# Conditioned transformer layer with split-precision attention and a gated feed-forward

A Trainium2 kernel in raw Bass, and a series of changes to it. Each change is traced through the code, then its result is given.

The kernel runs one transformer layer in stages: conditioning vectors, normalised and rotated queries, keys and values, attention, output projection, and a gated feed-forward done in two halves. Stage B, the attention, walks 32 units (eight head groups times four query blocks) as four loop trips of eight unrolled units. For each unit the tensor engine forms scores, the scalar engine writes their exponentials into the eight-slot ring `pt`, and the tensor engine multiplies each tile by `vg` into `ps_o`. Pool sums the sixteen tiles into `acc` for the denominators, partly with accumulating DMAs whose landings count on `pair_in`, and partly with adds counted on `pool_added`. The sync stream loads queries, keys, values and row maxima and stores the results, and counting semaphores with initial credits order all streams.

## The inputs

The reference program's inputs, by name, type and shape:

~~~text
x: float32 [2, 2048, 512]
cond_1024: float32 [2, 512]
L0_cond_g1: float32 [512]
L0_cond_g2: float32 [512]
L0_cond_w_qkv: float32 [512, 1536]
L0_cond_b_qkv: float32 [1536]
L0_cond_w_ao: float32 [512, 512]
L0_cond_b_ao: float32 [512]
L0_cond_w_fc: float32 [512, 4096]
L0_cond_b_fc: float32 [4096]
L0_cond_w_fo: float32 [2048, 512]
L0_cond_b_fo: float32 [512]
L0_cond_w_t1: float32 [512, 1024]
L0_cond_b_t1: float32 [1024]
L0_cond_w_t2: float32 [512, 2048]
L0_cond_b_t2: float32 [2048]
~~~

## The kernel

This version passes the check below. Parts that the changes do not touch are left out, as marked.

~~~python
from contextlib import ExitStack
import concourse.bass as bass
from concourse import mybir
F32 = mybir.dt.float32
F32R = mybir.dt.float32r
ALU = mybir.AluOpType
ACT = mybir.ActivationFunctionType
AX = mybir.AxisListType
NB, T, D, H = 2, 2048, 512, 16
HD = D // H
F = 4 * D
P = 128
KT = D // P
TB = 512
SUB = TB // P
NJ = T // TB
GH = P // HD
NG = NB * H // GH
NK = T // P
UNITS = NG * NJ
EPS = 1.1920928955078125e-07
SCALE = 1.0 / HD ** 0.5
C_BT1, C_BT2, C_G1, C_G2, C_BQK, C_COND, C_BFC = 0, 8, 24, 28, 32, 40, 48
C_ALL = C_BFC + 2 * F // P
A1, B1, A2, B2 = range(4)
def f32(ap):
    return ap.bitcast(F32)
class Memory:
    def __init__(self, nc, stack, stage):
        self.nc, self.stack, self.stage = nc, stack, stage
    def sb(self, name, shape, dt=F32):
        return self.stack.enter_context(self.nc.sbuf_tensor(f"{self.stage}_{name}", shape, dt))
    def ps(self, name, banks):
        return self.stack.enter_context(self.nc.psum_tensor(f"{self.stage}_{name}", [P, banks, 512], F32))
    def sem(self, name):
        return self.stack.enter_context(self.nc.semaphore(f"{self.stage}_{name}"))
def rms_newton(dve, ms, r, y, e, sqrt_done, n, own, base, rstd_ready):
# ... lines 38 to 43 left out
    dve.wait_ge(own, base + 3)
    dve.tensor_scalar(e[:], e[:], -0.5, 1.5, ALU.mult, ALU.add).then_inc(own, 1)
    dve.wait_ge(own, base + 4)
    dve.tensor_tensor(y[:], y[:], e[:], ALU.mult).then_inc(rstd_ready, 1)
def stage_p(nc, io, keep):
    with ExitStack() as stack:
# ... lines 50 to 68 left out
        def _(sp):
            for name, at, n in (("b_t1", C_BT1, 8), ("b_t2", C_BT2, 16), ("g1", C_G1, 4), ("g2", C_G2, 4),
                                ("b_fc", C_BFC, 32)):
                sp.dma_start(rows[at:at + n, :], io[name].rearrange("(m p) -> m p", p=P)).then_inc(rows_in, 16)
            sp.dma_start(rows[C_BQK:C_BQK + 8, :],
                         io["b_qkv"][0:2 * D].rearrange("(m p) -> m p", p=P)).then_inc(rows_in, 16)
            sp.dma_start(rows[C_COND:C_COND + 8, :],
                         io["cond"].rearrange("b (k p) -> (b k) p", p=P)).then_inc(rows_in, 16)
            sp.dma_start(wt1[:], io["w_t1"].rearrange("(k p) n -> p k n", p=P)).then_inc(wt1_in, 16)
            sp.dma_start(wt2[:], io["w_t2"].rearrange("(k p) n -> p k n", p=P)).then_inc(wt2_in, 16)
            sp.dma_start(keep["x"][:], io["x"][0, 0:TB].rearrange("(s p) c -> p s c", p=P)).then_inc(later_in, 16)
            sp.dma_start(keep["w_ao"][:], io["w_ao"].rearrange("(k p) n -> p k n", p=P)).then_inc(later_in, 16)
            sp.wait_ge(later_in, 32)
        @block.scalar
        def _(act):
            for k in range(KT):
                act.dma_start(wraw[:, k, :], io["w_qkv"][k * P:(k + 1) * P, :]).then_inc(w_in[k], 16)
            act.dma_start(keep["bv"][:], io["b_v"].rearrange("(o n) -> o n", o=1).broadcast_to([P, D])).then_inc(bc_in, 16)
            act.dma_start(keep["cos"][:], io["cos"]).then_inc(bc_in, 16)
            act.dma_start(keep["sin"][:], io["sin"]).then_inc(bc_in, 16)
            act.wait_ge(hb_ready, 1)
            act.activation(gate[:], hb[:, KT:2 * KT, :], ACT.Silu).then_inc(gate_ready, 1)
            act.wait_ge(bc_in, 48)
        @block.gpsimd
        def _(pool):
            pool.memset(ident[:], 0.0).then_inc(ident_done, 1)
            pool.wait_ge(ident_done, 1)
            pool.affine_select(out=ident[:], in_=ident[:], compare_op=ALU.not_equal, fill=1.0, base=0,
                               pattern=[[-1, P]], channel_multiplier=1).then_inc(ident_done, 1)
            pool.memset(ones[:], 1.0).then_inc(ident_done, 1)
        @block.tensor
        def _(pe):
            pe.wait_ge(ident_done, 3)
            pe.wait_ge(rows_in, 7 * 16)
            pe.transpose(ps[:, 0, 0:C_ALL], rows[:], ident[0:C_ALL, 0:C_ALL]).then_inc(rowsT, 1)
            pe.wait_ge(chan_ready, 1)
            pe.wait_ge(wt1_in, 16)
            cond = chan[:, C_COND:C_COND + 8].rearrange("p (b k) -> p k b", b=NB)
            for n in range(2 * KT):
                for k in range(KT):
                    last = pe.matmul(ps[:, 1, NB * n:NB * n + NB], wt1[:, k, n * P:(n + 1) * P], cond[:, k, :],
                                     start=k == 0, stop=k == KT - 1)
            last.then_inc(t1_done, 1)
            pe.wait_ge(zt_ready, 1)
            pe.wait_ge(wt2_in, 16)
            for n in range(4 * KT):
                for k in range(KT):
                    last = pe.matmul(ps[:, 0, 256 + NB * n:256 + NB * n + NB], wt2[:, k, n * P:(n + 1) * P],
                                     zt[:, k, :], start=k == 0, stop=k == KT - 1)
            last.then_inc(t2_done, 1)
        @block.vector
        def _(dve):
# ... lines 121 to 137 left out
            dve.tensor_tensor(hb[:], ps[:, 1, 0:2 * KT * NB].rearrange("p (n b) -> p n b", b=NB),
                              chan[:, C_BT1:C_BT1 + 8].unsqueeze(2).broadcast_to([P, 8, NB]), ALU.add).then_inc(hb_ready, 1)
            dve.wait_ge(gate_ready, 1)
            dve.tensor_tensor(zt[:], hb[:, 0:KT, :], gate[:], ALU.mult).then_inc(zt_ready, 1)
# ... lines 142 to 144 left out
            for b in range(NB):
                for shift, a, g in ((0, A1, C_G1), (2 * KT, A2, C_G2)):
                    link(dve.tensor_scalar(cond_ab[:, b, a, :], tp[:, shift + KT:shift + 2 * KT, b], 1.0, None, ALU.add))
                    link(dve.tensor_tensor(cond_ab[:, b, a, :], cond_ab[:, b, a, :], chan[:, g:g + KT], ALU.mult))
                    link(dve.tensor_copy(cond_ab[:, b, a + 1, :], tp[:, shift:shift + KT, b]))
def stage_a(nc, io, keep, scratch):
    with ExitStack() as stack:
# ... lines 152 to 174 left out
        NT = 2 * KT
        xv = io["x"].rearrange("b (j s p) c -> b j p s c", j=NJ, s=SUB)
        vv = scratch["v"].rearrange("(b g) p (j s) c -> b j s p g c", b=NB, j=NJ)
        block = stack.enter_context(nc.Block())
        def run(eng, body):
            with eng.Fori(0, NJ - 1) as it:
                for s in range(2):
                    body(it, s, True)
            for s in range(2):
                body(NJ - 1, s, s == 0)
        @block.sync
        def _(sp):
# ... lines 187 to 192 left out
            def body(it, s, more):
                blk = 2 * it + s
                for t in range(NT):
                    tile = NT * blk + t
                    sp.wait_ge(hi_ready, tile + 1)
                    sp.dma_start(scratch["qk_hi"][t // KT, s * KT + t % KT, :, bass.ds(it * TB, TB)], f32(q_hi[:, t % 2, :])).then_inc(stored[t % 2], 16)
                    sp.wait_ge(lo_ready, tile + 1 + 2)
                    sp.dma_start(scratch["qk_lo"][t // KT, s * KT + t % KT, :, bass.ds(it * TB, TB)], f32(q_lo[:, t % 2, :])).then_inc(stored[t % 2], 16)
                if more and not (isinstance(it, int) and s == 0):
                    sp.wait_ge(xn_done, SUB * (blk + 2))
                    sp.dma_start(x[:], xv[s, it + 1]).then_inc(x_in, 16)
                for i in range(SUB):
                    sp.wait_ge(v_ready, SUB * blk + i + 1 + 2)
                    sp.dma_start(vv[s, it, i], vsb[:, i % 2, :].rearrange("p (g c) -> p g c", g=KT)).then_inc(v_stored[i % 2], 16)
# ... lines 207 to 211 left out
        def _(act):
            act.sem_inc(q_ready, 4)
            act.sem_inc(hhi_done, 2)
            def squares(n):
                act.wait_ge(x_in, 16 * (n + 1))
                if not (isinstance(n, int) and n == 0):
                    act.wait_ge(xT_done, KT * n)
                for i in range(SUB):
# ... lines 220 to 240 left out
            def body(it, s, more):
                blk = 2 * it + s
                for t in range(NT):
                    tile = NT * blk + t
                    act.wait_ge(qk_ps, tile + 1)
                    act.wait_ge(qc_ready, tile + 1)
                    act.wait_ge(shuf_done, tile + 1)
                    act.activation(q[:, t % 2, :], ps_qk[:, t % 4, :], ACT.Identity,
                                   bias=chan[:, C_BQK + t:C_BQK + t + 1]).then_inc(q_ready, 1)
                    if t:
                        round_q(blk, t - 1)
                    if more:
                        if t == 2:
                            squares(blk + 1)
                        if t == 3:
                            roots(blk + 1)
                        if t == 4:
                            normalise(blk + 1)
                round_q(blk, NT - 1)
                if more:
                    for c in range(KT):
                        round_h(blk + 1, 1 - s, c)
# ... lines 263 to 269 left out
        def _(pool):
            pool.sem_inc(qc_ready, 2)
            def body(it, s, more):
                for t in range(NT):
                    tile = NT * (2 * it + s) + t
                    pool.wait_ge(q_ready, tile + 1 + 4)
                    pool.wait_ge(lo_ready, tile + 1)
                    pool.nop(nofuse=True)
                    pool.tensor_tensor(qc[:, t % 2, :], q[:, t % 2, :], cos[:, bass.ds(it * TB, TB)], ALU.mult).then_inc(qc_ready, 1)
            run(pool, body)
        @block.vector
        def _(dve):
# ... lines 282 to 287 left out
            def means(n):
                dve.wait_ge(ss_done, n + 1)
                dve.tensor_scalar(ms[:], ss[:], 1.0 / D, EPS, ALU.mult, ALU.add).then_inc(ms_ready, 1)
            def rstd(n):
                rms_newton(dve, ms, root, y, e, sqrt_done, n + 1, own, 4 * n, rstd_ready)
            def modulate(n, s, lo=0, hi=KT + 1):
                for c in range(lo, hi):
                    item = KT * n + c
                    if c < KT:
# ... lines 297 to 299 left out
                        dve.tensor_scalar(hf[:, c % 2, :], ps_t[:, c % 2, :], cond_ab[:, s, A1, c:c + 1],
                                          cond_ab[:, s, B1, c:c + 1], ALU.mult, ALU.add).then_inc(hf_ready, 1)
                    if c:
                        dve.wait_ge(hhi_done, item + 2)
# ... lines 304 to 309 left out
            def body(it, s, more):
# ... lines 311 to 315 left out
                for t in range(NT):
# ... lines 317 to 331 left out
                    dve.wait_ge(qc_ready, tile + 1 + 2)
                    dve.tensor_tensor(qc[:, t % 2, :], qc[:, t % 2, :], rot[:, t % 2, :], ALU.add).then_inc(qp_ready, 1)
                split_lo(NT - 1)
                if more:
                    modulate(blk + 1, 1 - s, 0, 2)
                for i in range(SUB):
                    if i == 2 and more:
                        modulate(blk + 1, 1 - s, 2)
                    dve.wait_ge(v_ps, SUB * blk + i + 1 + 4)
                    dve.wait_ge(v_stored[i % 2], 16 * (SUB // 2 * blk + i // 2 + 1))
                    dve.tensor_tensor(vsb[:, i % 2, :], ps_v[:, i % 2, :], bv[:], ALU.add).then_inc(v_ready, 1)
            run(dve, body)
        @block.tensor
        def _(pe):
            pe.sem_inc(v_ps, 4)
            def transposes(n, lo, hi, first=False):
                pe.wait_ge(xn_done, SUB * (n + 1))
                for c in range(lo, hi):
                    if not (first and c < 2):
                        pe.wait_ge(hf_ready, KT * n + c + 1)
                    for i in range(SUB):
                        last = pe.transpose(ps_t[:, c % 2, i * P:(i + 1) * P], xn[:, i, c * P:(c + 1) * P], ident[:])
                    last.then_inc(xT_done, 1)
            transposes(0, 0, KT, first=True)
            def body(it, s, more):
                blk = 2 * it + s
# ... lines 358 to 369 left out
                for i in range(SUB):
                    if i == 2 and more:
                        transposes(blk + 1, 2, KT)
                    pe.wait_ge(v_ready, SUB * blk + i + 1)
                    n = 0
                    for k in range(KT):
                        for w, h in ((w_hi, h_hi), (w_lo, h_hi), (w_hi, h_lo)):
                            last = pe.matmul(ps_v[:, i % 2, :], h[s][:, k, i * P:(i + 1) * P], w[:, k, 2 * D:3 * D],
                                             start=n == 0, stop=n == 3 * KT - 1)
                            n += 1
                    last.then_inc(v_ps, 1)
            run(pe, body)
PAIRS = NK // 2 - 1
ADDS = PAIRS + 1
RING = 8
LEAD = 2
EARLY = 4
def stage_b(nc, io, keep, scratch):
    with ExitStack() as stack:
        m = Memory(nc, stack, "b")
        ident, ones = keep["ident"], keep["ones"]
        KR, QR = 3 * HD, 3 * HD + 2
        ks = [m.sb(f"ks{i}", [QR, GH, T], F32R) for i in range(2)]
        qs = [m.sb(f"qs{i}", [QR, GH, TB], F32R) for i in range(4)]
        vg = [m.sb(f"vg{i}", [P, NK, P]) for i in range(2)]
        pt = m.sb("pt", [P, RING, GH, TB])
        acc = [m.sb(f"acc{i}", [P, GH, TB]) for i in range(2)]
        one_rows = pt[0:2, 0:T // TB].rearrange("p r h n -> p (r h n)")
        mpart = [m.sb(f"mpart{i}", [P, GH * SUB, 4]) for i in range(2)]
        mneg = m.sb("mneg", [P, GH * SUB])
# ... lines 400 to 403 left out
        ps_s, ps_m, ps_o, ps_d = m.ps("s", LEAD), m.ps("m", EARLY), m.ps("o", 1), m.ps("d", 1)
        k_in, v_in, m_in = ([m.sem(f"{n}{i}") for i in range(2)] for n in ("k_in", "v_in", "m_in"))
        q_in = [m.sem(f"q_in{i}") for i in range(4)]
        pair_in = [m.sem(f"pair_in{i}") for i in range(2)]
        names = ("ones_in", "st_done", "p_ready", "pv_done", "max_ps", "max_done", "mneg_ready", "mT_ps", "mhi_ready",
                 "mlo_ready", "o_init", "o_read", "d_ps", "d_read", "recip", "o_stored", "pool_added", "ones_ready",
                 "m_out", "d_out", "dcol_in", "r_out")
        (ones_in, st_done, p_ready, pv_done, max_ps, max_done, mneg_ready, mT_ps, mhi_ready,
         mlo_ready, o_init, o_read, d_ps, d_read, recip, o_stored, pool_added, ones_ready,
         m_out, d_out, dcol_in, r_out) = (m.sem(n) for n in names)
        ITEMS = GH * SUB * 4
        ORDER, TURN = "smsmmsms", 10
        PER = ITEMS // NK
        AHEAD = PER * (NK - TURN)
        assert ORDER.count("m") == PER and ORDER.count("s") == GH
        D_AT = 7
        def added(u, n):
            return ADDS * u + ADDS + (n + 3 if n < PAIRS - 1 else 2 + ADDS)
        STEPS = GH * NK
        assert ITEMS == STEPS
        qk_hi = scratch["qk_hi"].rearrange("k g (h d) n -> k g d h n", h=GH)
        qk_lo = scratch["qk_lo"].rearrange("k g (h d) n -> k g d h n", h=GH)
        block = stack.enter_context(nc.Block())
        def run(eng, body):
            with eng.Fori(0, UNITS // 8) as pair:
                for j in range(8):
                    body(8 * pair + j, pair, j)
        @block.sync
        def _(sp):
            sp.sem_inc(o_stored, 16)
            sp.sem_inc(d_out, 16)
            sp.sem_inc(r_out, 16 * GH)
            def load_keys(G, i, r, half):
                src = qk_hi if r != 1 else qk_lo
                heads = slice(GH // 2 * half, GH // 2 * (half + 1))
                sp.dma_start(f32(ks[i][r * HD:(r + 1) * HD, heads, :]), src[1, G][:, heads, :]).then_inc(k_in[i], 16)
            def load_values(G, i, half):
                part = slice(NK // 2 * half, NK // 2 * (half + 1))
                sp.dma_start(vg[i][:, part, :], scratch["v"][G][:, part, :]).then_inc(v_in[i], 16)
            def load_piece(j, G, i, step):
                piece = 3 * (j % 4) + step
                if piece < 6:
                    load_keys(G, i, piece // 2, piece % 2)
                elif piece < 8:
                    load_values(G, i, piece % 2)
            def load_queries(G, c, i):
                for r, src in enumerate((qk_hi, qk_hi, qk_lo)):
                    sp.dma_start(f32(qs[i][r * HD:(r + 1) * HD, :, :]), src[0, G, :, :, c * TB:(c + 1) * TB]).then_inc(q_in[i], 16)
            def load_maxima(n, i, qslot):
                for row, (src, ready, credit) in enumerate(((m_hi, mhi_ready, 0), (m_lo, mlo_ready, 1))):
                    sp.wait_ge(ready, n + 1 + credit)
                    sp.dma_start(scratch["m"][i, row].rearrange("(r p) -> r p", p=P), f32(src[:])).then_inc(m_out, 16)
                sp.wait_ge(m_out, 32 * (n + 1))
                sp.dma_start(f32(qs[qslot][KR:QR, :, :]).rearrange("r h n -> r (h n)"), scratch["m"][i]).then_inc(m_in[i], 16)
            def store_output(n, G, c):
                sp.wait_ge(o_read, n + 1)
                sp.dma_start(scratch["o"][G, :, c * TB:(c + 1) * TB], o_sb[:]).then_inc(o_stored, 16)
            def spread_denominators(n):
                sp.wait_ge(d_read, n + 2)
                sp.dma_start(scratch["d"], d_sb[0:P:HD, :]).then_inc(d_out, 16)
                sp.wait_ge(d_out, 16 * (n + 2))
                sp.wait_ge(r_out, 16 * GH * (n + 1))
                sp.dma_start(dcol[:], scratch["d"].rearrange("h (r c) -> (h r) c", r=HD)).then_inc(dcol_in, 16)
            def store_reciprocals(n, G, c):
                sp.wait_ge(recip, n + 1)
                dst = scratch["r"][G, :, c * TB:(c + 1) * TB].rearrange("h (r c) -> h r c", r=HD)
                for h in range(GH):
                    sp.dma_start(dst[h], dcol[h * HD:(h + 1) * HD, :]).then_inc(r_out, 16)
            load_queries(0, 0, 0)
            for half in range(2):
                for r in range(3):
                    load_keys(0, 0, r, half)
            for half in range(2):
                load_values(0, 0, half)
            sp.wait_ge(ones_ready, 1)
            for i in range(2):
                sp.dma_start(f32(ks[i][KR:QR, :, :]).rearrange("r h n -> r (h n)"), one_rows).then_inc(ones_in, 16)
            load_queries(0, 1, 1)
            load_maxima(0, 0, 0)
            def body(u, pair, j):
                sp.wait_ge(st_done, STEPS * (u + 1))
                load_queries((2 * pair + (j + 2) // 4) % NG, (j + 2) % 4, (j + 2) % 4)
                nG, ni = (2 * pair + j // 4 + 1) % NG, (j // 4 + 1) % 2
                G, c = (2 * pair + (j + 7) // 4 + NG - 2) % NG, (j + 3) % 4
                store_output(u, G, c)
                sp.wait_ge(pv_done, NK * u + RING - 1 + 3)
                load_piece(j, nG, ni, 0)
                sp.wait_ge(pv_done, NK * u + RING - 1 + 6)
                load_piece(j, nG, ni, 1)
                spread_denominators(u)
                load_maxima(u + 1, (j + 1) % 2, (j + 1) % 4)
                load_piece(j, nG, ni, 2)
                store_reciprocals(u, G, c)
            run(sp, body)
            store_output(UNITS, NG - 1, NJ - 1)
            spread_denominators(UNITS)
            store_reciprocals(UNITS, NG - 1, NJ - 1)
            sp.wait_ge(o_stored, 16 * (UNITS + 2))
            sp.wait_ge(r_out, 16 * GH * (UNITS + 2))
            sp.wait_ge(m_in[0], 16 * (UNITS // 2 + 1))
            for i in range(2):
                sp.wait_ge(q_in[i], 48 * (UNITS // 4 + 1))
            sp.wait_ge(k_in[0], 96 * (NG // 2 + 1))
            sp.wait_ge(v_in[0], 32 * (NG // 2 + 1))
        @block.scalar
        def _(act):
            act.sem_inc(p_ready, STEPS)
            act.sem_inc(d_read, 1)
            def read_products(u):
                act.wait_ge(pv_done, NK * u + RING - 1)
                act.wait_ge(o_stored, 16 * (u + 1))
                act.activation(o_sb[:], ps_o[:, 0, :], ACT.Copy).then_inc(o_read, 1)
            def read_denominators(u):
                act.wait_ge(d_ps, u + 1 + 1)
                act.wait_ge(d_out, 16 * (u + 1))
                act.activation(d_sb[:], ps_d[:, 0, :], ACT.Copy).then_inc(d_read, 1)
            def slot_free(u, kt, pair, j):
                act.wait_ge(pv_done, NK * u + kt + 1)
                old = (kt - RING) % NK
                if old >= 2 and old % 2 == 0:
                    g = PAIRS * (j if kt >= RING else j - 1) + old // 2 - 1
                    if g >= 0:
                        act.wait_ge(pair_in[g % 2], 16 * (PAIRS * 4 * pair + g // 2 + 1 + g % 2))
                    else:
                        act.wait_ge(pool_added, added(u - 1, old // 2 - 1))
                elif old >= 2:
                    act.wait_ge(pool_added, added(u if kt >= RING else u - 1, old // 2 - 1))
                else:
                    act.wait_ge(pool_added, ADDS * u + ADDS + 1)
            act.wait_ge(ones_ready, 3)
            act.wait_ge(o_init, 1)
            def body(u, pair, j):
                for kt in range(NK):
                    slot_free(u, kt, pair, j)
                    for h in range(GH):
                        i = GH * kt + h
                        act.wait_ge(st_done, STEPS * (u + 1) + i + 1)
                        act.activation(pt[:, kt % RING, h, :], ps_s[:, i % LEAD, :], ACT.Exp,
                                       scale=SCALE).then_inc(p_ready, 1)
                        if kt == 0 and h == LEAD - 1:
                            read_products(u)
                    if kt == D_AT + 1:
                        read_denominators(u)
            run(act, body)
            read_products(UNITS)
            read_denominators(UNITS)
        @block.gpsimd
        def _(pool):
            pool.memset(one_rows, 1.0).then_inc(ones_ready, 1)
            pool.memset(acc[1][:], 1.0).then_inc(ones_ready, 1)
            pool.wait_ge(ones_in, 32)
            pool.memset(pt[:, RING - 2:RING, :, :], 1.0).then_inc(ones_ready, 1)
            pool.wait_ge(ones_ready, 3)
            pool.dma_start(pt[:, RING - 1, :, :], pt[:, RING - 2, :, :], accum_op=ALU.add).then_inc(pair_in[1], 16)
            pool.sem_inc(pool_added, ADDS)
            def first_pair(u, slot):
                pool.wait_ge(p_ready, STEPS * (u + 1) + GH * 2)
                pool.wait_ge(d_ps, u + 1)
                pool.tensor_tensor(acc[slot][:], pt[:, 0, :, :], pt[:, 1, :, :], ALU.add).then_inc(pool_added, 1)
            def fold_pair(u, j, pair, n):
                kt = 2 * n + 3
                pool.wait_ge(pv_done, NK * u + RING - 1 + kt + 1)
                pool.nop(nofuse=True)
                pool.dma_start(pt[:, kt % RING, :, :], pt[:, (kt - 1) % RING, :, :], accum_op=ALU.add).then_inc(pair_in[(PAIRS * j + n) % 2], 16)
            def add_pair(u, j, pair, n, slot):
                g = PAIRS * j + n
                pool.wait_ge(pair_in[g % 2], 16 * (PAIRS * 4 * pair + g // 2 + 1 + g % 2))
                pool.wait_ge(pool_added, added(u, n) - 1)
                pool.tensor_tensor(acc[slot][:], acc[slot][:], pt[:, (2 * n + 3) % RING, :, :], ALU.add).then_inc(pool_added, 1)
            def body(u, pair, j):
                first_pair(u, j % 2)
                fold_pair(u, j, pair, 0)
                add_pair(u - 1, j - 1, pair, PAIRS - 1, (j + 1) % 2)
                for n in range(1, PAIRS):
                    fold_pair(u, j, pair, n)
                    add_pair(u, j, pair, n - 1, j % 2)
            run(pool, body)
            pool.sem_inc(pool_added, 1)
            add_pair(UNITS - 1, 7, UNITS // 8 - 1, PAIRS - 1, 1)
        @block.vector
        def _(dve):
            dve.sem_inc(max_done, ITEMS)
            dve.sem_inc(mlo_ready, 1)
            def maxima(n, slot, lo, hi):
                for i in range(lo, hi):
                    dve.wait_ge(max_ps, ITEMS * n + i + 1)
                    dve.tensor_reduce(mpart[slot][:, i // 4, i % 4:i % 4 + 1], ps_m[:, i % EARLY, :], AX.X, ALU.max).then_inc(max_done, 1)
            def finish_max(n, slot):
                dve.wait_ge(max_done, ITEMS * (n + 2))
                dve.tensor_reduce(mneg[:], mpart[slot][:], AX.X, ALU.max, negate=True).then_inc(mneg_ready, 1)
            def split_max(n):
                dve.wait_ge(mT_ps, n + 1)
# ... lines 596 to 605 left out
            maxima(1, 1, PER, AHEAD)
            def body(u, pair, j):
                at = AHEAD
                for kt in range(NK):
                    if kt == TURN:
                        finish_max(u + 1, (j + 1) % 2)
                        at = 0
                    ahead = 1 if kt < TURN else 2
                    maxima(u + ahead, (j + ahead) % 2, at, at + PER)
                    at += PER
                    if kt == TURN + 1:
                        split_max(u + 1)
                    if kt == NK - 2:
                        invert(u)
            run(dve, body)
            invert(UNITS)
        @block.tensor
        def _(pe):
            pe.sem_inc(pv_done, RING - 1)
            pe.sem_inc(d_ps, 1)
            pe.sem_inc(st_done, STEPS)
            def maxima(n, kslot, qslot, lo, hi):
                for i in range(lo, hi):
                    h, s, k = i // 16, i // 4 % 4, i % 4
                    pe.wait_ge(max_done, ITEMS * (n + 1) + i + 1 - EARLY)
                    pe.matmul(ps_m[:, i % EARLY, :], qs[qslot][0:KR, h, s * P:(s + 1) * P],
                              ks[kslot][0:KR, h, k * TB:(k + 1) * TB], start=True, stop=True).then_inc(max_ps, 1)
            def denominators(u, slot):
                pe.wait_ge(pool_added, added(u - 1, PAIRS - 1))
                pe.wait_ge(mlo_ready, u + 2)
                pe.wait_ge(d_read, u + 1)
                for h in range(GH):
                    last = pe.matmul(ps_d[h * HD:(h + 1) * HD, 0, :], ones[:, 0:HD], acc[slot][:, h, :], start=True, stop=True)
                last.then_inc(d_ps, 1)
            def operands(j, pair):
                pe.wait_ge(q_in[j % 4], 48 * (2 * pair + j // 4 + 1))
                pe.wait_ge(k_in[j // 4 % 2], 96 * (pair + j // 8 + 1))
            def turn_max(n):
                pe.wait_ge(mneg_ready, n + 1)
                pe.transpose(ps_d[0:GH * SUB, 0, 0:P], mneg[:], ident[:]).then_inc(mT_ps, 1)
            def scores(n, kslot, qslot, i):
                kt, h = i // GH, i % GH
                pe.wait_ge(p_ready, STEPS * (n + 1) + i + 1 - LEAD)
                pe.matmul(ps_s[:, i % LEAD, :], ks[kslot][0:QR, h, kt * P:(kt + 1) * P], qs[qslot][0:QR, h, :],
                          start=True, stop=True).then_inc(st_done, 1)
            for i in range(SUB):
                last = pe.matmul(ps_o[:, 0, i * P:(i + 1) * P], ones[:], ones[:], start=True, stop=True)
            last.then_inc(o_init, 1)
            operands(0, 0)
# ... lines 655 to 664 left out
            def body(u, pair, j):
                kslot, qslot = j // 4 % 2, j % 4
                nj = j + 1
                nk, nq = nj // 4 % 2, nj % 4
                at = AHEAD
                for kt in range(NK):
                    i = GH * kt + LEAD
                    if kt == TURN:
                        operands(j + 2, pair)
                        at = 0
                    for what in ORDER:
                        if what == "s":
                            if i == STEPS:
                                pe.wait_ge(m_in[nj % 2], 16 * (4 * pair + nj // 2 + 1))
                            if i < STEPS:
                                scores(u, kslot, qslot, i)
                            else:
                                scores(u + 1, nk, nq, i - STEPS)
                            i += 1
                        else:
                            if kt < TURN:
                                maxima(u + 1, nk, nq, at, at + 1)
                            else:
                                maxima(u + 2, (j + 2) // 4 % 2, (j + 2) % 4, at, at + 1)
                            at += 1
                    if kt == TURN:
                        pe.wait_ge(d_read, u + 2)
                        turn_max(u + 1)
                    if kt == 0:
                        pe.wait_ge(o_read, u + 1)
                        if j % 4 == 0:
                            pe.wait_ge(v_in[kslot], 32 * (pair + 1))
                    pe.wait_ge(p_ready, STEPS * (u + 1) + GH * (kt + 1))
                    for h in range(GH):
                        last = pe.matmul(ps_o[h * HD:(h + 1) * HD, 0, :], vg[kslot][:, kt, h * HD:(h + 1) * HD],
                                         pt[:, kt % RING, h, :], start=kt == 0, stop=kt == NK - 1)
                    last.then_inc(pv_done, 1)
                    if kt == D_AT:
                        denominators(u, (j + 1) % 2)
            run(pe, body)
            denominators(UNITS, 1)
def stage_c(nc, io, keep, scratch):
    with ExitStack() as stack:
        m = Memory(nc, stack, "c")
# ... lines 709 to 733 left out
        xv = io["x"].rearrange("b (j s p) c -> b j p s c", j=NJ, s=SUB)
        yv = scratch["y0"].rearrange("b (j s p) c -> b j p s c", j=NJ, s=SUB)
        block = stack.enter_context(nc.Block())
        @block.sync
        def _(sp):
            sp.sem_inc(y0_stored, 16)
            def load_outputs(it, s):
                src = scratch["o"].rearrange("(b g) p n -> b p g n", b=NB)
                sp.dma_start(o[s][:], src[s, :, :, bass.ds(it * TB, TB)]).then_inc(o_in[s], 16)
                inv = scratch["r"].rearrange("(b g) h n -> b h g n", b=NB)
                for h in range(GH):
                    sp.dma_start(r[s][h * HD:(h + 1) * HD, :, :],
                                 inv[s, h:h + 1, :, bass.ds(it * TB, TB)].broadcast_to([HD, KT, TB])).then_inc(o_in[s], 16)
            def body(it, s, more):
                blk = 2 * it + s
                if more:
                    sp.wait_ge(olo_ready, KT * (blk + 1))
                    load_outputs(it + 1, s)
                sp.wait_ge(y0_ready, SUB * (blk + 2))
                sp.dma_start(yv[s, it], y0[:]).then_inc(y0_stored, 16)
                if more:
                    sp.dma_start(x[s][:], xv[s, it + 1]).then_inc(x_in[s], 16)
# ... lines 756 to 765 left out
        def _(pool):
# ... lines 767 to 777 left out
            def add_bias(it, s):
                pool.wait_ge(x_in[s], 16 * (it + 1))
                for i in range(SUB):
                    pool.tensor_tensor(x[s][:, i, :], x[s][:, i, :], bao[:], ALU.add).then_inc(xb_ready, 1)
            def body(it, s, more):
                blk = 2 * it + s
                pool.wait_ge(x2_ready, SUB * (blk + 1) + 2 * SUB)
                pool.wait_ge(y0_stored, 16 * (blk + 1))
                for i in range(SUB):
                    pool.tensor_tensor(y0[:, i, :], x2[:, i, :], bfo[:], ALU.add).then_inc(y0_ready, 1)
                if more:
                    normalise(it + 1, s)
                    add_bias(it + 1, s)
# ... lines 791 to 801 left out
        def _(act):
# ... lines 803 to 812 left out
            def body(it, s, more):
# ... lines 814 to 824 left out
                for c in range(KT):
# ... lines 826 to 829 left out
                    act.wait_ge(hhi_done, item + 1 + 2)
                    act.dma_start(scratch["h_hi"][s * KT + c, :, bass.ds(it * TB, TB)], f32(h_hi[:, c % 2, :])).then_inc(h_stored[c % 2], 16)
                    act.wait_ge(h_ready, item + 1 + 2)
                    act.dma_start(scratch["h_lo"][s * KT + c, :, bass.ds(it * TB, TB)], f32(h_lo[:, c % 2, :])).then_inc(h_stored[c % 2], 16)
                if more:
                    round_outputs(it + 1, s)
# ... lines 836 to 847 left out
        def _(dve):
# ... lines 849 to 854 left out
            def residual(it, s):
                blk = 2 * it + s
                dve.wait_ge(xb_ready, SUB * (blk + 1))
                for i in range(SUB):
                    dve.wait_ge(ps_done, SUB * blk + i + 1 + 2 * SUB)
                    if i == 0:
                        dve.wait_ge(xn_done, SUB * (blk + 1))
                        dve.wait_ge(y0_ready, SUB * (blk + 1))
                    dve.tensor_tensor(x2[:, i, :], ps_y[:, i, :], x[s][:, i, :], ALU.add).then_inc(x2_ready, 1)
            def body(it, s, more):
                blk = 2 * it + s
                dve.wait_ge(ss_done, blk + 1)
                dve.tensor_scalar(ms[:], ss[:], 1.0 / D, EPS, ALU.mult, ALU.add).then_inc(ms_ready, 1)
                rms_newton(dve, ms, root, y, e, sqrt_done, blk + 1, own, 4 * blk, rstd_ready)
                if more:
                    residual(it + s, 1 - s)
                for c in range(KT + 1):
                    item = KT * blk + c
                    if c < KT:
                        dve.wait_ge(xT_done, item + 1 + KT)
                        dve.wait_ge(hhi_done, item + 1)
                        dve.wait_ge(h_ready, item + 1)
                        dve.tensor_scalar(hf[:, c % 2, :], ps_t[:, c, :], cond_ab[:, s, A2, c:c + 1],
                                          cond_ab[:, s, B2, c:c + 1], ALU.mult, ALU.add).then_inc(hf_ready, 1)
                    if c:
                        dve.wait_ge(hhi_done, item + 2)
                        dve.tensor_tensor(h_lo[:, (c - 1) % 2, :], hf[:, (c - 1) % 2, :], f32(h_hi[:, (c - 1) % 2, :]),
                                          ALU.subtract).then_inc(h_ready, 1)
# ... lines 883 to 905 left out
            def body(it, s, more):
                blk = 2 * it + s
                if more:
                    project(it + s, 1 - s)
                pe.wait_ge(xn_done, SUB * (blk + 2))
                for c in range(KT):
                    pe.wait_ge(hf_ready, KT * blk + c + 1)
                    for i in range(SUB):
                        last = pe.transpose(ps_t[:, c, i * P:(i + 1) * P], xn[:, i, c * P:(c + 1) * P], ident[:])
                    last.then_inc(xT_done, 1)
# ... lines 916 to 921 left out
def stage_d(nc, io, keep, scratch, out, half):
    with ExitStack() as stack:
        m = Memory(nc, stack, f"d{half}")
        NF = F // P // 2
        raw1 = m.sb("raw1", [P, 2, 2, KT, P])
# ... lines 927 to 942 left out
        GATE, VALUE = 1, 0
        block = stack.enter_context(nc.Block())
        def run(eng, body, split):
            for f in range(2):
                split(f)
            body(0, 0, split)
            body(0, 1, None)
            with eng.Fori(1, NJ) as it:
                for s in range(2):
                    body(it, s, None)
        @block.sync
        def _(sp):
# ... lines 955 to 960 left out
            def load_y(it, s):
                sp.wait_ge(y_stored[s], 16 * (it + 1))
                sp.dma_start(y[s][:], src[s, it]).then_inc(y_in[s], 16)
            def body(it, s, more):
                sp.wait_ge(y_done, SUB * (2 * it + s + 1) + SUB)
                sp.dma_start(dst[s, it], y[s][:]).then_inc(y_stored[s], 16)
                if more:
                    load_h(it + 1, s)
                    load_y(it + 1, s)
# ... lines 970 to 982 left out
        def _(pool):
            for f in range(NF):
                if f >= 2:
                    pool.wait_ge(w_ready, f - 1)
                for t in range(2):
                    pool.dma_start(raw1[:, f % 2, t], w_fc[t, half * NF + f]).then_inc(w_in[f % 2], 16)
                pool.dma_start(raw2[:, f % 2, :], io["w_fo"][(half * NF + f) * P:(half * NF + f + 1) * P, :]).then_inc(w_in[f % 2], 16)
        @block.scalar
        def _(act):
            act.sem_inc(sg_ready, 2)
            act.sem_inc(uhi_ready, 2)
            def split(f):
                act.wait_ge(w_in[f % 2], 48 * (f // 2 + 1))
                act.activation(w1_hi[:, f], raw1[:, f % 2], ACT.Copy)
                act.activation(w2_hi[:, f], raw2[:, f % 2], ACT.Copy).then_inc(whi_done, 1)
            def body(it, s, split):
                for f in range(NF):
                    n = NF * (2 * it + s) + f
                    act.wait_ge(g_ps, n + 1)
                    act.wait_ge(uf_ready, n + 1)
                    t = C_BFC + F // P + half * NF + f
                    act.activation(sg[:, f % 2, :], ps_g[:, f % 2, :], ACT.Silu, bias=chan[:, t:t + 1]).then_inc(sg_ready, 1)
                    act.wait_ge(uf_ready, n + 1 + 2)
                    act.wait_ge(fo_done, n + 1)
                    act.activation(u_hi[:, f % 2, :], uf[:, f % 2, :], ACT.Copy).then_inc(uhi_ready, 1)
                    if split and f + 2 < NF:
                        split(f + 2)
            run(act, body, split)
        @block.vector
        def _(dve):
# ... lines 1013 to 1019 left out
            def body(it, s, split):
                blk = 2 * it + s
                for f in range(NF):
                    n = NF * blk + f
                    dve.wait_ge(a_ps, n + 1)
                    dve.wait_ge(sg_ready, n + 1 + 2)
                    dve.wait_ge(uhi_ready, n + 1)
                    dve.wait_ge(ulo_ready, n + 1)
                    t = C_BFC + half * NF + f
                    dve.scalar_tensor_tensor(uf[:, f % 2, :], ps_a[:, f % 2, :], chan[:, t:t + 1], sg[:, f % 2, :],
                                             ALU.add, ALU.mult).then_inc(uf_ready, 1)
                    dve.wait_ge(uhi_ready, n + 1 + 2)
                    dve.tensor_tensor(u_lo[:, f % 2, :], uf[:, f % 2, :], f32(u_hi[:, f % 2, :]), ALU.subtract).then_inc(ulo_ready, 1)
                    if split and f + 2 < NF:
                        split(f + 2)
                dve.wait_ge(y_in[s], 16 * (it + 1))
                dve.wait_ge(fo_done, NF * (blk + 1) + 2)
                for i in range(SUB):
                    dve.tensor_tensor(y[s][:, i, :], y[s][:, i, :], ps_y[:, i, :], ALU.add).then_inc(y_done, 1)
            run(dve, body, split)
        @block.tensor
# ... lines 1041 to 1066 left out
            def body(it, s, more):
                for f in range(NF):
                    if f < NF - 1:
                        hidden(it, s, f + 1)
                    elif more:
                        hidden(it + s, 1 - s, 0)
                    project(it, s, f)
# ... lines 1074 to 1079 left out
def build(nc, io, out):
    scratch = {}
    for name, shape in (("qk_hi", (2, NG, P, T)), ("qk_lo", (2, NG, P, T)), ("v", (NG, P, NK, P)), ("o", (NG, P, T)),
                        ("h_hi", (NG, P, T)), ("h_lo", (NG, P, T)), ("y0", (NB, T, D)),
                        ("y1", (NB, T, D)), ("m", (2, 2, GH * TB)), ("d", (GH, TB)), ("r", (NG, GH, T))):
        scratch[name] = nc.dram_tensor(f"scratch_{name}", shape, F32, kind="Internal").ap()
# ... lines 1086 to 1103 left out
_INS = {"x": "x", "cond": "cond_1024"} | {
    n: f"L0_cond_{n}" for n in ("g1", "g2", "w_qkv", "b_qkv", "w_ao", "b_ao", "w_fc", "b_fc", "w_fo", "b_fo",
                                "w_t1", "b_t1", "w_t2", "b_t2")}
def _rotary_tables():
# ... lines 1108 to 1113 left out
    return (np.ascontiguousarray(np.tile(cos, (GH, 1)).astype(np.float32)),
            np.ascontiguousarray(np.tile(sin, (GH, 1)).astype(np.float32)))
def kernel(**inputs):
# ... lines 1117 to 1124 left out
    for name, a in arrays.items():
        io[name[3:]] = nc.dram_tensor(name, a.shape, mybir.dt.from_np(a.dtype), kind="ExternalInput").ap()
    io["b_v"] = io["b_qkv"][2 * D:3 * D]
    out = nc.dram_tensor("out", (NB, T, D), F32, kind="ExternalOutput").ap()
# ... lines 1129 to 1132 left out
~~~

## The check

Each version is built for the chip and then run in the instruction-level simulator with its race detector on. The run must end, and the outputs must be finite and agree with the reference within bounds. A version can fail by a data race (a PSUM bank conflict among them), a semaphore race, a deadlock, NaN or inf, wrong values, a read of memory that it has not written, or a refusal by the build. The simulator fills memory that was never written with NaN and refuses most reads of bytes that still belong to an earlier tile.

## Change 1, to the kernel above

~~~diff
--- before.py
+++ after.py
@@ -379,8 +379,8 @@
                             n += 1
                     last.then_inc(v_ps, 1)
             run(pe, body)
-PAIRS = NK // 2 - 1
-ADDS = PAIRS + 1
+PAIRS = NK // 2
+ADDS = PAIRS - 1
 RING = 8
 LEAD = 2
 EARLY = 4
@@ -418,7 +418,9 @@
         assert ORDER.count("m") == PER and ORDER.count("s") == GH
         D_AT = 7
         def added(u, n):
-            return ADDS * u + ADDS + (n + 3 if n < PAIRS - 1 else 2 + ADDS)
+            return ADDS * u + ADDS + (n + 1 if n < PAIRS - 1 else 1 + ADDS)
+        def landed(u, n):
+            return 16 * (PAIRS // 2 * u + n // 2 + 1 + n % 2)
         STEPS = GH * NK
         assert ITEMS == STEPS
         qk_hi = scratch["qk_hi"].rearrange("k g (h d) n -> k g d h n", h=GH)
@@ -520,16 +522,11 @@
             def slot_free(u, kt, pair, j):
                 act.wait_ge(pv_done, NK * u + kt + 1)
                 old = (kt - RING) % NK
-                if old >= 2 and old % 2 == 0:
-                    g = PAIRS * (j if kt >= RING else j - 1) + old // 2 - 1
-                    if g >= 0:
-                        act.wait_ge(pair_in[g % 2], 16 * (PAIRS * 4 * pair + g // 2 + 1 + g % 2))
-                    else:
-                        act.wait_ge(pool_added, added(u - 1, old // 2 - 1))
-                elif old >= 2:
-                    act.wait_ge(pool_added, added(u if kt >= RING else u - 1, old // 2 - 1))
+                v = u if kt >= RING else u - 1
+                if old % 2 == 0 and (kt >= RING or j):
+                    act.wait_ge(pair_in[old // 2 % 2], landed(v, old // 2))
                 else:
-                    act.wait_ge(pool_added, ADDS * u + ADDS + 1)
+                    act.wait_ge(pool_added, added(v, max(old // 2, 1)))
             act.wait_ge(ones_ready, 3)
             act.wait_ge(o_init, 1)
             def body(u, pair, j):
@@ -556,30 +553,30 @@
             pool.wait_ge(ones_ready, 3)
             pool.dma_start(pt[:, RING - 1, :, :], pt[:, RING - 2, :, :], accum_op=ALU.add).then_inc(pair_in[1], 16)
             pool.sem_inc(pool_added, ADDS)
-            def first_pair(u, slot):
-                pool.wait_ge(p_ready, STEPS * (u + 1) + GH * 2)
-                pool.wait_ge(d_ps, u + 1)
-                pool.tensor_tensor(acc[slot][:], pt[:, 0, :, :], pt[:, 1, :, :], ALU.add).then_inc(pool_added, 1)
-            def fold_pair(u, j, pair, n):
-                kt = 2 * n + 3
+            def fold_pair(u, n):
+                kt = 2 * n + 1
                 pool.wait_ge(pv_done, NK * u + RING - 1 + kt + 1)
                 pool.nop(nofuse=True)
-                pool.dma_start(pt[:, kt % RING, :, :], pt[:, (kt - 1) % RING, :, :], accum_op=ALU.add).then_inc(pair_in[(PAIRS * j + n) % 2], 16)
-            def add_pair(u, j, pair, n, slot):
-                g = PAIRS * j + n
-                pool.wait_ge(pair_in[g % 2], 16 * (PAIRS * 4 * pair + g // 2 + 1 + g % 2))
-                pool.wait_ge(pool_added, added(u, n) - 1)
-                pool.tensor_tensor(acc[slot][:], acc[slot][:], pt[:, (2 * n + 3) % RING, :, :], ALU.add).then_inc(pool_added, 1)
+                pool.dma_start(pt[:, kt % RING, :, :], pt[:, (kt - 1) % RING, :, :], accum_op=ALU.add).then_inc(pair_in[n % 2], 16)
+            def add_pair(u, n, slot):
+                pool.wait_ge(pair_in[n % 2], landed(u, n))
+                if n == 1:
+                    pool.wait_ge(d_ps, u + 1)
+                    first = pt[:, 1, :, :]
+                else:
+                    pool.wait_ge(pool_added, added(u, n) - 1)
+                    first = acc[slot][:]
+                pool.tensor_tensor(acc[slot][:], first, pt[:, (2 * n + 1) % RING, :, :], ALU.add).then_inc(pool_added, 1)
             def body(u, pair, j):
-                first_pair(u, j % 2)
-                fold_pair(u, j, pair, 0)
-                add_pair(u - 1, j - 1, pair, PAIRS - 1, (j + 1) % 2)
-                for n in range(1, PAIRS):
-                    fold_pair(u, j, pair, n)
-                    add_pair(u, j, pair, n - 1, j % 2)
+                fold_pair(u, 0)
+                add_pair(u - 1, PAIRS - 1, (j + 1) % 2)
+                fold_pair(u, 1)
+                pool.wait_ge(pair_in[0], landed(u, 0))
+                for n in range(2, PAIRS):
+                    fold_pair(u, n)
+                    add_pair(u, n - 1, j % 2)
             run(pool, body)
-            pool.sem_inc(pool_added, 1)
-            add_pair(UNITS - 1, 7, UNITS // 8 - 1, PAIRS - 1, 1)
+            add_pair(UNITS - 1, PAIRS - 1, 1)
         @block.vector
         def _(dve):
             dve.sem_inc(max_done, ITEMS)
~~~

The change folds all eight tile pairs of a unit by accumulating DMA, drops `first_pair`, and recounts `pair_in` and `pool_added` through `landed` and `added`. Two things are to be checked: whether each `landed` target is reached only when the named fold has landed, and whether `slot_free` lets a `pt` slot be rewritten only after its fold or add has finished with it.

`pair_in[0]` receives folds 0, 2, 4 and 6 of a unit and `pair_in[1]` folds 1, 3, 5 and 7, each 16, after one early landing on `pair_in[1]`. `landed` counts `4u + n // 2 + 1 + n % 2`, which is that number. `fold_pair(u, 2)` follows the wait for `landed(u, 0)`; each fold 3 to 7 follows the add that waited for the fold two before; the next unit's folds 0 and 1 follow the adds of folds 6 and 7. One semaphore never has two folds in flight, so each target names one landing.

An even tile is the source of fold `old // 2`, and `slot_free` waits for that landing, or, for tiles 0 to 7 where `j` is 0, for the add behind it. An odd tile holds a sum read by add `old // 2`, tile 1 by add 1, hence `max(old // 2, 1)`. Adds make `7u + 8` to `7u + 14`, as `added` says, and 7 + 7 * 32 = 231 meets the closing add. The tightest wait, tile 9, needs product 5, already reachable.

Verdict: it passes the check.

Result: the version passed the check.

## Change 2, to the kernel above

~~~diff
--- before.py
+++ after.py
@@ -503,8 +503,8 @@
             sp.wait_ge(m_in[0], 16 * (UNITS // 2 + 1))
             for i in range(2):
                 sp.wait_ge(q_in[i], 48 * (UNITS // 4 + 1))
-            sp.wait_ge(k_in[0], 96 * (NG // 2 + 1))
-            sp.wait_ge(v_in[0], 32 * (NG // 2 + 1))
+            sp.wait_ge(k_in[0], 48 * (NG // 2 + 1))
+            sp.wait_ge(v_in[0], 16 * (NG // 2 + 1))
         @block.scalar
         def _(act):
             act.sem_inc(p_ready, STEPS)
@@ -517,16 +517,10 @@
                 act.wait_ge(d_ps, u + 1 + 1)
                 act.wait_ge(d_out, 16 * (u + 1))
                 act.activation(d_sb[:], ps_d[:, 0, :], ACT.Copy).then_inc(d_read, 1)
-            def slot_free(u, kt, pair, j):
+            def slot_free(u, kt):
                 act.wait_ge(pv_done, NK * u + kt + 1)
                 old = (kt - RING) % NK
-                if old >= 2 and old % 2 == 0:
-                    g = PAIRS * (j if kt >= RING else j - 1) + old // 2 - 1
-                    if g >= 0:
-                        act.wait_ge(pair_in[g % 2], 16 * (PAIRS * 4 * pair + g // 2 + 1 + g % 2))
-                    else:
-                        act.wait_ge(pool_added, added(u - 1, old // 2 - 1))
-                elif old >= 2:
+                if old >= 2:
                     act.wait_ge(pool_added, added(u if kt >= RING else u - 1, old // 2 - 1))
                 else:
                     act.wait_ge(pool_added, ADDS * u + ADDS + 1)
@@ -534,7 +528,7 @@
             act.wait_ge(o_init, 1)
             def body(u, pair, j):
                 for kt in range(NK):
-                    slot_free(u, kt, pair, j)
+                    slot_free(u, kt)
                     for h in range(GH):
                         i = GH * kt + h
                         act.wait_ge(st_done, STEPS * (u + 1) + i + 1)
~~~

The change halves the closing targets on `k_in[0]` and `v_in[0]` in the sync stream and makes `slot_free` wait on `pool_added` for every slot. Two things are to be checked: whether every load into `ks[0]` and `vg[0]` is known to have landed before the stage ends, and whether each `pool_added` target in `slot_free` can be reached before the tile that waits for it.

Slot 0 takes five groups of six key and two value transfers, 480 on `k_in[0]` and 160 on `v_in[0]`; the closing targets are now 240 and 80. The last keys go out in units 28 and 29. `operands(j + 2, pair)` in unit 30 asks for 480, and the sync stream's `st_done` wait in unit 31 needs scores issued after it. The last values go out in unit 30, ahead of that body's `load_maxima`, whose two 16-row stores run on all 16 engines of the same queue. An engine's semaphore write lands after its earlier writes, so `sp.wait_ge(m_out, 32 * (n + 1))` passes with `vg[0]` filled.

Pool makes eight adds per unit. Tiles 0 to 5 wait on adds behind products up to tile 15 of unit `u - 1`. Tiles 6 and 7 need `8u + 10`, behind `fold_pair(u, j, pair, 0)` and so product 3. Tiles 8 and 9 need `8u + 9`, behind exponentials 0 and 1. Tiles 10 to 15 need products 5, 7 and 9. Each product needs no exponential past its own tile, so every target is reached.

Verdict: it passes the check.

Result: the version passed the check.

## Change 3, to the kernel above

~~~diff
--- before.py
+++ after.py
@@ -503,8 +503,8 @@
             sp.wait_ge(m_in[0], 16 * (UNITS // 2 + 1))
             for i in range(2):
                 sp.wait_ge(q_in[i], 48 * (UNITS // 4 + 1))
-            sp.wait_ge(k_in[0], 96 * (NG // 2 + 1))
-            sp.wait_ge(v_in[0], 32 * (NG // 2 + 1))
+            sp.wait_ge(k_in[0], 48 * (NG // 2 + 1))
+            sp.wait_ge(v_in[0], 16 * (NG // 2 + 1))
         @block.scalar
         def _(act):
             act.sem_inc(p_ready, STEPS)
~~~

The change halves the targets of the sync stream's two closing waits on `k_in[0]` and `v_in[0]`, leaving the loads as they were. Two things are to be checked: whether the last loads into `ks[0]` are known to have landed before the stage's memory is reused, and whether the last loads into `vg[0]` are known to have landed by then.

`load_piece` numbers its pieces `3 * (j % 4) + step`, so the last six key transfers into `ks[0]` go out in units 28 and 29 and take `k_in[0]` from 384 to 480. In unit 30 the tensor stream's `operands(j + 2, pair)` asks for 96 * 5 = 480. Unit 30's later scores follow that wait, and the sync stream's `st_done` wait in unit 31 needs all of them. The keys are known to have landed although the closing target is 240.

The last two value transfers go out in unit 30 and take `v_in[0]` from 128 to 160. The tensor stream asks for 128 at most, and the closing wait for 80. After them in the same body, `load_maxima` stores `m_hi` and `m_lo`, 16 rows each, hence on all 16 engines of the sync queue, and waits for both on `m_out`. The Trainium skill's page "DMA: Bandwidth & Descriptors" states that an engine's semaphore write lands only after its earlier writes. `vg[0]` is therefore filled before that wait passes, and both closing waits are already met.

Verdict: it passes the check.

Result: the version passed the check.

## Change 4, on top of change 1

~~~diff
--- before.py
+++ after.py
@@ -379,8 +379,8 @@
                             n += 1
                     last.then_inc(v_ps, 1)
             run(pe, body)
-PAIRS = NK // 2
-ADDS = PAIRS - 1
+PAIRS = NK // 2 - 1
+ADDS = PAIRS + 1
 RING = 8
 LEAD = 2
 EARLY = 4
~~~

The change sets `PAIRS` to `NK // 2 - 1` and `ADDS` to `PAIRS + 1`, leaving the functions that use them alone. Two things are to be checked: whether the `fold_pair` and `add_pair` calls still cover all sixteen tiles of a unit, and whether the targets from `landed` and `added` match the increments that `pair_in` and `pool_added` receive per unit.

With `PAIRS` at 7, `body` issues folds 0 to 6, which pair tiles 0 to 13. Tiles 14 and 15 are never folded or added, so the denominators lack them. Pool makes six adds per unit, `add_pair(u - 1, 6)` and adds 1 to 5, while `added` steps by `ADDS`, now 8. `pair_in[0]` receives four folds per unit, while `landed` steps by 3.

The first harm comes in unit 0. After `fold_pair(0, 0)`, Pool runs `add_pair(-1, 6)`. It waits for `landed(-1, 6)` = 16 on `pair_in[0]`, which that fold supplies, and for `added(-1, 6) - 1` = 8, the initial credit. It then reads `pt[:, (2 * n + 1) % RING, :, :]`, which is slot 5. The set-up filled only slots 6 and 7 across all partitions.

The scalar stream cannot have written slot 5. At tile 4, `slot_free` waits for `added(-1, 6)` = 9, the count that this same add makes, and tile 5 comes after tile 4. The add reads slot 5 before anything has been written there, ahead of every later miscount.

Verdict: it reads memory that it has not written, or goes out of bounds.

Result: the version read memory that it had not written, or went out of bounds.

~~~text
RuntimeError: Attempt to read data for sbuf tensor b_pt (id: 50) accessed memory that's uninitialized
~~~

## Change 5, to the kernel above

~~~diff
--- before.py
+++ after.py
@@ -639,7 +639,7 @@
                 last.then_inc(d_ps, 1)
             def operands(j, pair):
                 pe.wait_ge(q_in[j % 4], 48 * (2 * pair + j // 4 + 1))
-                pe.wait_ge(k_in[j // 4 % 2], 96 * (pair + j // 8 + 1))
+                pe.wait_ge(k_in[j // 4 % 2], 48 * (pair + j // 8 + 1))
             def turn_max(n):
                 pe.wait_ge(mneg_ready, n + 1)
                 pe.transpose(ps_d[0:GH * SUB, 0, 0:P], mneg[:], ident[:]).then_inc(mT_ps, 1)
~~~

The change lowers the per-group target on `k_in` in `operands` from 96 to 48, leaving the key loads as they were. Two things are to be checked: whether the new target is reached only after all six `load_keys` transfers of the group have landed, and whether every `maxima` and `scores` read of `ks` is ordered after the transfer that wrote its rows.

The prologue issues six key transfers into `ks[0]`, parts 0 to 2 for heads 0 and 1 and then parts 0 to 2 for heads 2 and 3. Each adds 16 to `k_in[0]`, so the whole group is 96. Nothing in the sync stream stands between them, and all six can be in flight together. The tensor stream calls `operands(0, 0)` ahead of its units, and the target there is now 48 * (0 + 0 + 1) = 48. Every transfer posts one count per engine as that engine's share lands, and the engines finish independently. A value of 48 may be the first three transfers whole, or a mixture of shares of all six.

`operands` is the only printed wait of the tensor stream on `k_in`; `maxima` and `scores` wait for other semaphores. Both functions index `ks[kslot]` by `h` over all four heads and read all three parts. With 48 reached, half of the group's bytes can still be on their way. The wait names no definite landing, which is a semaphore race at its first use.

Verdict: it fails with a semaphore race.

Result: the version failed with a semaphore race.

~~~text
SemaphoreRace: PE (I-19113) waits for semaphore $144 b_k_in0 >= 48, which can be met by SP (I-2754) (incremented it to 16), SP (I-2755) (incremented it to 32), SP (I-2756) (incremented it to 48) and also by SP (I-2757) (incremented it to 64), SP (I-2758) (incremented it to 80), SP (I-2759) (incremented it to 96): on hardware the wait may pass after either.
~~~

## Change 6, on top of change 1

~~~diff
--- before.py
+++ after.py
@@ -561,6 +561,7 @@
             def add_pair(u, n, slot):
                 pool.wait_ge(pair_in[n % 2], landed(u, n))
                 if n == 1:
+                    pool.wait_ge(pair_in[0], landed(u, 0))
                     pool.wait_ge(d_ps, u + 1)
                     first = pt[:, 1, :, :]
                 else:
@@ -571,7 +572,6 @@
                 fold_pair(u, 0)
                 add_pair(u - 1, PAIRS - 1, (j + 1) % 2)
                 fold_pair(u, 1)
-                pool.wait_ge(pair_in[0], landed(u, 0))
                 for n in range(2, PAIRS):
                     fold_pair(u, n)
                     add_pair(u, n - 1, j % 2)
~~~

The change moves the wait for `landed(u, 0)` on `pair_in[0]` from the Pool `body` into `add_pair`, under `n == 1`. Two things are to be checked: whether `pair_in[0]` can reach that target only through the landing of `fold_pair(u, 0)`, given when `fold_pair(u, 2)` is issued, and whether `add_pair(u, 1, ...)` reads `pt[:, 1, :, :]` only after its fold has landed.

`fold_pair(u, 0)` and `fold_pair(u, 2)` both add 16 to `pair_in[0]`. Pool now issues folds 0, 1 and 2 before it enters `add_pair(u, 1, ...)`, where the moved wait stands. Fold 2 itself waits only for product 5. In unit 0 that product needs exponentials 0 to 5, whose `pool_added` targets are 7 or less and met by the credit of 7. So fold 2 can start with fold 0 still in flight. The Trainium skill's page "DMA: Bandwidth & Descriptors" warns that two transfers in flight on one semaphore fill each other's count. The value 16 can mix engines of both folds.

The read of `pt[:, 1, :, :]` is covered: `add_pair` first waits on `pair_in[1]` for fold 1, which ran behind fold 0 on the same 16 engines.

The scalar stream has no such cover. At tile 8 of unit 0, `act.wait_ge(pair_in[old // 2 % 2], landed(v, old // 2))` asks for 16 and then lets slot 0, the source of fold 0, be rewritten. Either fold can satisfy that wait, a semaphore race.

Verdict: it fails with a semaphore race.

Result: the version failed with a semaphore race.

~~~text
SemaphoreRace: Activation (I-37918) waits for semaphore $154 b_pair_in0 >= 16, which can be met by Pool (I-12115) (incremented it to 16) and also by Pool (I-12154) (incremented it to 32): on hardware the wait may pass after either.
~~~
